# A change to a kernel

A Trainium2 kernel in raw Bass. Each change is traced through the code before it is run; then its result is given, and at the end why.

## The inputs

From the reference program:

~~~python
kernel_name = 'mk_decoder_postln_d1_seqx_r8_e7f242'
~~~

The reference program's inputs, by name, type and shape:

~~~text
x: float32 [32, 128, 128]
ctx_1024: float32 [32, 77, 128]
L0_attn_Wq: float32 [128, 128]
L0_attn_bq: float32 [128]
L0_attn_Wk: float32 [128, 128]
L0_attn_bk: float32 [128]
L0_attn_Wv: float32 [128, 128]
L0_attn_bv: float32 [128]
L0_attn_Wo: float32 [128, 128]
L0_attn_bo: float32 [128]
L0_xattn_W_Q: float32 [16, 128, 64]
L0_xattn_W_K: float32 [16, 128, 64]
L0_xattn_W_V: float32 [16, 128, 64]
L0_xattn_W_O: float32 [1024, 128]
L0_ffn_Wr: float32 [128, 8]
L0_ffn_W1: float32 [8, 128, 512]
L0_ffn_b1: float32 [8, 512]
L0_ffn_W2: float32 [8, 512, 128]
L0_ffn_b2: float32 [8, 128]
~~~

## The kernel

This version passes the check below. Parts that the changes do not touch are left out, as marked.

~~~python
from collections import namedtuple
from contextlib import ExitStack
import concourse.bass as bass
from concourse import mybir
ALU = mybir.AluOpType
ACT = mybir.ActivationFunctionType
AX = mybir.AxisListType
F32 = mybir.dt.float32
F32R = mybir.dt.float32r
BF16 = mybir.dt.bfloat16
I32 = mybir.dt.int32
P = 128
B = 32
PAIRS = B // 2
KEYS = 77
HEADS = 16
DK = 64
HK = HEADS * KEYS
CH = -(-HK // P)
HKP = CH * P
# ... lines 21 to 30 stand in the diff
ROW = P + E
RING_BANKS = 4
PHASES = 4
KEYS_MAIN = 64
KEYS_REST = KEYS - KEYS_MAIN
REST = 8 * KEYS_REST
# ... lines 37 to 88 left out
TOKENS = B * P
TOPK = max(4, -(-2 * TOKENS // E))
SB = TOPK // P
# ... lines 92 to 109 left out
def bank_of(at, name):
    return SLOT[at.first % PHASES][name] % RING_BANKS
# ... lines 112 to 114 left out
    bank = bank_of(at, name)
# ... lines 116 to 125 left out
def wait(eng, sem, count):
    if isinstance(count, int) and count <= 0:
        return
    eng.wait_ge(sem, count)
# ... lines 130 to 134 left out
    def at(p, first, nth, turn=None):
# ... lines 136 to 143 left out
def decoder_layer(nc, x, ctx_1024, ctx_rest, WqWkWo, Wv, bqkv, bo, W_Q, W_K, W_V, W_O, Wr, W1, b1, W2, b2, out):
    ctx = ExitStack()
    with ctx:
        def sb(name, shape, dt=F32):
            return ctx.enter_context(nc.sbuf_tensor(name, shape, dt))
        def sem(name):
            return ctx.enter_context(nc.semaphore(name))
        PS = ctx.enter_context(nc.psum_tensor("PS", [P, 8, 512], F32))
        ring = [PS[:, 3 + k, :] for k in range(RING_BANKS)]
        small = PS[:, 7, :]
        ident = sb("ident", [P, P])
# ... lines 155 to 157 left out
        brow = sb("brow", [1, P])
# ... lines 159 to 172 stand in the diff
            halves = [part(f"heads_{k}", [P, 2 * HEADS, P], F32R) for k in ("hi", "lo")]
# ... lines 174 to 209 stand in the diff
        landed = shared3[:, FC * TOPK:FC * TOPK + TOKENS].rearrange("p (b d) -> p b d", b=B)
        VO = [t.rearrange("p (e c d) -> p e c d", e=2, c=CH)
              for t in (VOeven[:, :], shared1[:, 0:2 * HKP])]
# ... lines 213 to 222 stand in the diff
        crcp = sb("crcp", [P, 2, HEADS])
# ... lines 224 to 229 left out
        gates = sb("gates", [P, B, E])
# ... lines 231 to 238 stand in the diff
        passed = sb("passed", [P, 3 + 4])
        npassed = sb("npassed", [P, 1])
        nextpat = sb("nextpat", [P, 4], I32)
# ... lines 242 to 245 left out
        thr8 = sb("thr8", [E, E])
        thrb = sb("thrb", [P, E])
        before = sb("before", [P, P], BF16)
# ... lines 249 to 267 stand in the diff
        mvf = sb("mvf", [P, B, 2])
# ... lines 269 to 277 stand in the diff
        wv_in = sem("wv_in")
        small_in = sem("small_in")
        route_in = sem("route_in")
# ... lines 281 to 287 left out
        free = [sem(f"ring_free{k}") for k in range(RING_BANKS)]
# ... lines 289 to 333 left out
        w2_in = sem("w2_in")
# ... lines 335 to 341 stand in the diff
        group_done = sem("group_done")
# ... lines 343 to 356 left out
        idx_done = sem("idx_done")
        gathered = [[sem(f"gathered{b}_{h}") for h in range(SB)] for b in range(3)]
        xeT_full = sem("xeT_full")
        xeT_done = sem("xeT_done")
        hid_full = sem("hid_full")
        hid_done = sem("hid_done")
        ye_full = sem("ye_full")
        ye_added = sem("ye_added")
# ... lines 365 to 370 stand in the diff
        fin_full = sem("fin_full")
# ... lines 372 to 384 left out
        def ring_wait_full(eng, at, name):
            wait(eng, full[bank_of(at, name)], fills_before(at, name) + 1)
        def ring_wait_copied(eng, at, name):
            wait(eng, free[bank_of(at, name)], fills_before(at, name) + 1)
        def last_divided(eng, half, done):
            h, n = HEADS // 2 * half, HEADS // 2
            for at_pn, a, b in ((h * KEYS_MAIN, 0, KEYS_MAIN), (HEADS * KEYS_MAIN + h * KEYS_REST, KEYS_MAIN, KEYS)):
                eng.tensor_tensor(
                    pn[:, 1, at_pn:at_pn + n * (b - a)].rearrange("p (h k) -> p h k", h=n),
                    pc[:, 1, :].rearrange("p (h k) -> p h k", h=HEADS)[:, h:h + n, a:b],
# ... lines 395 to 402 stand in the diff
        FOLD = SETUP.index(("fold", 0))
# ... lines 404 to 448 left out
        def _(sp):
# ... lines 450 to 501 left out
            def step(at):
# ... lines 503 to 517 left out
                if runs("cross", first):
                    clear(p)
# ... lines 520 to 527 stand in the diff
# ... lines 528 to 530 left out
            sp.dma_start(w1[:, :, :], W1[:, 0:LISTED, :]).then_inc(w1_in, 16)
            sp.dma_start(w2[:, :, :, :], W2[:, 0:LISTED, :, :]).then_inc(w2_in, 16)
            sp.dma_start(b2b[:, :, :].rearrange("p e d -> p (e d)"),
                         b2.rearrange("(a e) d -> a (e d)", a=1).to_broadcast([P, E * P])).then_inc(b2b_in, 16)
# ... lines 535 to 547 left out
            for c in range(B // 4):
# ... lines 549 to 552 left out
                sp.dma_start(out[:, 4 * c:4 * c + 4, :],
# ... lines 554 to 567 stand in the diff
            pool.memset(ones[:, :], 1.0).then_inc(consts, 1)
            pool.wait_ge(consts, 1)
            pool.affine_select(out=ident[:, :], in_=ident[:, :], compare_op=ALU.not_equal, fill=1.0,
# ... lines 571 to 593 left out
            def step(at):
                p, first, nth, turn = at
# ... lines 596 to 601 stand in the diff
                    wait(pool, x_in[1 - parity], 16 * (nth + 1))
                    for e in range(2):
                        i = pool.tensor_tensor(xbo[:, e, :], xin[1 - parity][:, e, :], wvo[:, 1, 0:P], ALU.add)
# ... lines 605 to 637 left out
                if prep:
                    wait(pool, var1, p + 2)
                    pool.tensor_tensor(rs1[:, :], ve1[:, :], mhalf[:, :], ALU.pow).then_inc(rstd1, 1)
# ... lines 641 to 644 left out
                elif cross:
# ... lines 646 to 660 stand in the diff
            def scatter(e):
# ... lines 662 to 680 stand in the diff
                                   mhalf[:, 0:1].to_broadcast([P, 4]), ALU.pow).then_inc(fin_rstd, 1)
        @block.scalar
        def _(act):
            act.dma_start(brow[:, 0:P], bo.rearrange("(a n) -> a n", a=1)).then_inc(small_in, 16)
            act.dma_start(bcol[:, :], bqkv).then_inc(small_in, 16)
            act.dma_start(wr[:, :], Wr).then_inc(route_in, 16)
# ... lines 687 to 700 left out
            def copy(at, name, dst, src):
                ring_wait_full(act, at, name)
                act.activation(dst, src, ACT.Copy).then_inc(free[bank_of(at, name)], 1)
            def step(at):
                p, first, nth, turn = at
                parity, phase = first % 2, first % PHASES
                def bank(name):
                    return ring[bank_of(at, name)]
# ... lines 709 to 812 left out
                if cross:
                    cross_pT(0)
# ... lines 815 to 821 stand in the diff
# ... lines 822 to 844 left out
            def copy_rows(e, h):
                act.wait_ge(xeT_full, 2 * e + h + 1)
                act.activation(xeT[:, 512 * h:512 * h + 512], PS[:, 3 + h, :], ACT.Copy).then_inc(xeT_done, 1)
            def gelu(k, h, c, bias):
# ... lines 849 to 882 stand in the diff
# ... lines 883 to 912 left out
            def link(i):
                links[0] += 1
                i.then_inc(chain, 1)
                dve.wait_ge(chain, links[0])
# ... lines 917 to 930 left out
            def step(at):
# ... lines 932 to 956 left out
                def last_shifted(k):
# ... lines 958 to 962 left out
                    dve.tensor_tensor(last_part(k, pc[:, 1, :]), s, cmax[:, 1, h].unsqueeze(2).to_broadcast([P, HEADS // 2, KEYS]),
                                      ALU.subtract).then_inc(last_sub, 1)
                def last_sums(k):
                    h = slice(HEADS // 2 * k, HEADS // 2 * (k + 1))
# ... lines 967 to 972 stand in the diff
                    dve.tensor_tensor(r2[:, e, :], ring[bank_of(at, name)][:, 0:P], x1[par][:, e, :],
                                      ALU.add).then_inc(free[bank_of(at, name)], 1)
                    ring_wait_copied(dve, at, name)
                    dve.bn_stats(st2[:, e, :], r2[:, e, :]).then_inc(ln2_steps, 1)
# ... lines 977 to 1003 left out
                def copy(name, dst, src):
                    ring_wait_full(dve, at, name)
                    dve.tensor_copy(dst, src).then_inc(free[bank_of(at, name)], 1)
# ... lines 1007 to 1076 left out
                if post:
# ... lines 1078 to 1083 stand in the diff
                if first == 0:
                    halves_of(at, ("VO first", 3), copy_half)
# ... lines 1086 to 1091 stand in the diff
                    dve.wait_ge(last_rcp, 2)
# ... lines 1093 to 1160 left out
            def make_idx(e):
                dve.wait_ge(list_full, e + 1)
# ... lines 1163 to 1179 stand in the diff
                dve.wait_ge(ye_full, 2 * e + h + 1)
                y = PS[:, 1 + h, :].rearrange("p (s d) -> p s d", d=P)
                dve.tensor_tensor(y, y, b2b[:, e:e + 1, :].to_broadcast([P, 4, P]), ALU.add).then_inc(ye_added, 1)
                dve.wait_ge(ye_added, 2 * e + h + 1)
                for s in range(4 * h, 4 * h + 4):
                    dve.wait_ge(gathered[e % 3][s], 16 * (e // 3 + 1))
                dve.tensor_tensor(ye[:, e % 2, 4 * h:4 * h + 4, :], y,
# ... lines 1187 to 1204 stand in the diff
                if e == 0 and first == 0:
                    dve.wait_ge(fin_x, 16)
                if added[0]:
                    dve.wait_ge(dense_added, added[0])
                for c in range(first, last):
                    dve.wait_ge(landed_in[c], 16 * (e + 1))
                    if e:
# ... lines 1212 to 1229 stand in the diff
                if e + 3 < LISTED:
                    make_idx(e + 3)
                if e >= 2:
                    add_landed(e - 2, 0, B // 8)
# ... lines 1234 to 1257 stand in the diff
                link(i)
                dve.tensor_scalar(vef[:, 4 * c:4 * c + 4], mvf[:, 4 * c:4 * c + 4, 1:2].rearrange("p b a -> p (b a)"), EPS,
# ... lines 1260 to 1268 stand in the diff
        def _(pe):
            pe.wait_ge(consts, 2)
            def keep_warm(n, bank=7):
                for _ in range(n):
# ... lines 1273 to 1278 stand in the diff
                    if SETUP_BANK[earlier] == SETUP_BANK[k]:
                        setup_wait_copied(pe, earlier)
                        break
                bank = PS[:, SETUP_BANK[k], :]
# ... lines 1283 to 1288 left out
                else:
# ... lines 1290 to 1294 left out
                    lo = DK * (g % 2)
# ... lines 1296 to 1301 left out
            def step(at):
                p, first, nth, turn = at
                parity, phase = first % 2, first % PHASES
                def unit(name):
                    ring_wait_free(pe, at, name)
# ... lines 1307 to 1316 stand in the diff
                        name = ("A", h)
                        done(products(unit(name)[:, 0:4 * KEYS],
                                      ((MT[0][:, h, :], hi), (MT[0][:, h, :], lo), (MT[1][:, h, :], hi))), name)
                def values(name):
                    kind, u = name
                    hi, lo = [t[:, 0 if kind == "VO first" else values_pair(at), :] for t in cmain]
# ... lines 1323 to 1351 left out
                def cross_out(e, par):
                    name = ("AV2", e)
                    bank = unit(name)
                    for c in range(CH):
# ... lines 1356 to 1360 left out
                        i = pe.matmul(bank[:, 0:P], pT[0:rows, e, c * P:(c + 1) * P], VO[par][0:rows, e, c, :],
                                      start=(c == 0), stop=(c == CH - 1))
# ... lines 1363 to 1372 stand in the diff
                    wait(pe, self_free, 3 * (p + 1))
# ... lines 1374 to 1511 left out
            def fold_queries():
# ... lines 1513 to 1517 left out
                pe.matmul(small[:, P + 2:P + 3], wT[:, 0, :], bcol[:, 1:2], start=True, stop=True).then_inc(qk_full, 1)
            fold_queries()
            attention_steps(pe, step)
            for k in range(RING_BANKS):
# ... lines 1522 to 1554 stand in the diff
            for g in range(2):
# ... lines 1556 to 1562 stand in the diff
            for r in range(ROUNDS):
# ... lines 1564 to 1570 stand in the diff
                pe.wait_ge(taken_done, 1 if a == 0 else 2)
                t = taken[:, a:z, :, :].rearrange("p e a b -> p (e a b)")
# ... lines 1573 to 1590 left out
            def transpose_rows(e, h):
                if e:
                    pe.wait_ge(xeT_done, 2 * (e - 1) + h + 1)
                for s in range(4):
                    pe.wait_ge(gathered[e % 3][4 * h + s], 16 * (e // 3 + 1))
                    i = pe.transpose(PS[:, 3 + h, s * P:(s + 1) * P], xg[:, e % 3, 4 * h + s, 0:P], ident[:, :])
                i.then_inc(xeT_full, 1)
            def hidden(e, h):
                pe.wait_ge(xeT_done, 2 * e + h + 1)
                for c in range(FC):
                    k = hidden_before(e) + FC * h + c
                    pe.wait_ge(hid_done, k - len(HID_BANKS) + 1)
# ... lines 1603 to 1632 stand in the diff
            make_list(1)
            dense(FC * 2 * IN_ROUTING - done_so_far[0])
# ... lines 1635 to 1637 left out
            for e in range(LISTED):
                hidden(e, 0)
# ... lines 1640 to 1677 stand in the diff
# ... lines 1678 to 1714 left out
~~~

## The check

Each version is built for the chip and then run in the instruction-level simulator with its race detector on. The run must end, and the outputs must be finite and agree with the reference within bounds. A version can fail by a data race, a semaphore race, a deadlock, NaN or inf, wrong values, a read of memory that it has not written, or a refusal by the build. The simulator fills memory that was never written with NaN and refuses most reads of bytes that still belong to an earlier tile.

## Change 1, to the kernel above

~~~diff
--- before.py
+++ after.py
@@ -21,10 +21,13 @@
 E = 8
 F = 512
 FC = F // P
-LISTED = E - 1
-DENSE = E - 1
-GROUPS_OF_FOUR = B // 4
-IN_ROUTING = 6
+LISTED = E - 2
+DENSES = E - LISTED
+PARTS = DENSES * B // 4
+IN_ROUTING = 8
+BETWEEN = {1: IN_ROUTING, 3: IN_ROUTING + 1}
+AT_END = IN_ROUTING + len(BETWEEN)
+KEPT = 8
 EPS = 1e-5
 SELF_SCALE = -1.0 / 8.0
 CROSS_SCALE = 1.0 / 8.0
@@ -159,14 +162,20 @@
         bcol = sb("bcol", [P, 3])
         wqk = sb("wqk", [P, P])
         bqk = sb("bqk", [P, 2])
-        shared1 = sb("shared1", [P, 3 * SB * ROW])
-        xg = shared1[:, :].rearrange("p (b s n) -> p b s n", b=3, s=SB)
+        shared1 = sb("shared1", [P, 2 * HKP + DENSES * F])
+        xg = shared1[:, 0:3 * SB * ROW].rearrange("p (b s n) -> p b s n", b=3, s=SB)
+        w1d_raw = shared1[:, 2 * HKP:2 * HKP + DENSES * F].rearrange("p (d f) -> p d f", d=DENSES)
         with ExitStack() as set_up_only:
             won = set_up_only.enter_context(nc.sbuf_tensor("won", [P, HEADS // 2, P], F32))
             wheadsT = set_up_only.enter_context(nc.sbuf_tensor("wheadsT", [P, 3, HEADS // 2, P], F32))
-        xall = sb("xall", [P, B, P])
+        xall_hi = sb("xall_hi", [P, B, P], F32R)
         wT = sb("wT", [P, 3, P])
         wvo = sb("wvo", [P, 2, P + 1])
+        xall_lo = sb("xall_lo", [P, B, P], F32R)
+        xall = [xall_hi, xall_lo]
+        wr = sb("wr", [P, E])
+        wrs = [sb(f"wr_{k}", [P, E], F32R) for k in ("hi", "lo")]
+        b1T = sb("b1T", [P, E * FC])
         with ExitStack() as attention:
             def part(name, shape, dt=F32):
                 return attention.enter_context(nc.sbuf_tensor(name, shape, dt))
@@ -174,36 +183,40 @@
             cT = [part(f"cT_{k}", [P, 4 * KEYS], F32R) for k in ("hi", "lo")]
             cmain = [part(f"cmain_{k}", [P, 2, 2 * KEYS_MAIN], F32R) for k in ("hi", "lo")]
             VOeven = part("VOeven", [P, 2 * HKP])
+            xboth = [part(f"xboth{k}", [P, 2, 2, P]) for k in range(2)]
+            xin = [t[:, 0, :, :] for t in xboth]
+            xT = [t[:, 1, :, :] for t in xboth]
+            cin = part("cin", [P, 4 * KEYS])
+            crin = part("crin", [P, REST])
+            crest = [part(f"crest_{k}", [P, REST], F32R) for k in ("hi", "lo")]
+            stage = part("stage", [REST, 2, 4 * P])
+            xbo = part("xbo", [P, 2, P])
+            qT = part("qT", [P, 2, P])
+            vs = part("vs", [P, 2, P + 1])
+            skey = part("skey", [P, 2])
+            smin = part("smin", [P, 2])
+            pself = part("pself", [P, 2, P])
+            ssum = part("ssum", [P, 2])
+            srcp = part("srcp", [P, 2])
+            pselfT = part("pselfT", [P, 2, P])
+            st1 = part("st1", [P, 2, 6])
+            mv1 = part("mv1", [P, 2, 2])
+            ve1 = part("ve1", [P, 2])
+            rs1 = part("rs1", [P, 2])
+            x1 = [part(f"x1_{k}", [P, 2, P]) for k in range(2)]
+            x1T = part("x1T", [P, 2, P])
         MT = [t[:, 0:HEADS, :] for t in halves]
         NN = [t[:, HEADS:2 * HEADS, :] for t in halves]
         fin = sb("fin", [P, B, P])
         w1 = sb("w1", [P, LISTED, F])
         w2 = sb("w2", [P, LISTED, FC, P])
         b2b = sb("b2b", [P, E, P])
-        wr = sb("wr", [P, E])
-        b1T = sb("b1T", [P, E * FC])
-        xboth = [sb(f"xboth{k}", [P, 2, 2, P]) for k in range(2)]
-        xin = [t[:, 0, :, :] for t in xboth]
-        xT = [t[:, 1, :, :] for t in xboth]
-        cin = sb("cin", [P, 4 * KEYS])
-        crin = sb("crin", [P, REST])
-        crest = [sb(f"crest_{k}", [P, REST], F32R) for k in ("hi", "lo")]
-        stage = sb("stage", [REST, 2, 4 * P])
-        xbo = sb("xbo", [P, 2, P])
-        qT = sb("qT", [P, 2, P])
-        vs = sb("vs", [P, 2, P + 1])
-        skey = sb("skey", [P, 2])
-        smin = sb("smin", [P, 2])
-        pself = sb("pself", [P, 2, P])
-        ssum = sb("ssum", [P, 2])
-        srcp = sb("srcp", [P, 2])
-        pselfT = sb("pselfT", [P, 2, P])
-        st1 = sb("st1", [P, 2, 6])
-        mv1 = sb("mv1", [P, 2, 2])
-        ve1 = sb("ve1", [P, 2])
-        rs1 = sb("rs1", [P, 2])
-        x1 = [sb(f"x1_{k}", [P, 2, P]) for k in range(2)]
-        x1T = sb("x1T", [P, 2, P])
+        yd = sb("yd", [P, KEPT, 4 * P])
+        slot = sb("slot", [P, E, 2, B])
+        taken = sb("taken", [P, E, 2, B], BF16)
+        above = sb("above", [P, 3, 2 * P], BF16)
+        gatesT = sb("gatesT", [P, 2 * P])
+        slothi = sb("slothi", [P, E, B], I32)
         shared3 = sb("shared3", [P, FC * TOPK + TOKENS])
         A = shared3[:, 0:6 * HK].rearrange("p (b n) -> p b n", b=6)
         hid = shared3[:, 0:FC * TOPK].rearrange("p (c t) -> p c t", c=FC)
@@ -213,10 +226,19 @@
         pc = sb("pc", [P, 2, HK])
         onehot = pc[:, :, :].rearrange("p e n -> p (e n)")[:, 0:B * P // 2].bitcast(BF16).rearrange(
             "p (b s) -> p b s", b=B)
+        pc_flat = pc[:, :, :].rearrange("p e n -> p (e n)")
+        hot8 = pc_flat[:, B * P // 2:B * P // 2 + B * SB // 2].bitcast(BF16).rearrange("p (b s) -> p b s", b=B)
+        tokens = pc_flat[:, B * P // 2 + B * SB // 2:B * P // 2 + 3 * B * SB // 2].bitcast(BF16).rearrange(
+            "p (b s a) -> p b s a", b=B, a=2)
         pn = sb("pn", [P, 2, HKP])
+        pn_flat = pn[:, :, :].rearrange("p e n -> p (e n)")
+        sloti, slotlo = [pn_flat[:, 2 * TOPK + E * B * k:2 * TOPK + E * B * (k + 1)].bitcast(I32).rearrange(
+            "p (e b) -> p e b", e=E) for k in range(2)]
         ye = pn[:, :, :].rearrange("p e n -> p (e n)")[:, 0:2 * TOPK].rearrange("p (b s d) -> p b s d", b=2, s=SB)
         pT = sb("pT", [P, 2, HKP])
         xeT = pT[:, 0, 0:TOPK]
+        totals = pT[:, 1, 0:2 * E * B]
+        slot2 = pT[:, 1, 2 * E * B:4 * E * B].rearrange("p (e a b) -> p e a b", e=E, a=2)
         first_rest = pT[0:REST, 1, 0:8 * P].rearrange("p (u n) -> p u n", u=2)
         cmax = sb("cmax", [P, 2, HEADS])
         csum = sb("csum", [P, 2, HEADS])
@@ -231,8 +253,6 @@
         gmax = sb("gmax", [P, B])
         gsum = sb("gsum", [P, B])
         grcp = sb("grcp", [P, B])
-        gatesT = sb("gatesT", [P, 2 * P])
-        above = sb("above", [P, 3, 2 * P], BF16)
         count = sb("count", [P, 2, 3 + 4], BF16)
         group = sb("group", [P, P], BF16)
         groupi = sb("groupi", [P, P], I32)
@@ -249,19 +269,10 @@
         beforef = sb("beforef", [P, P])
         onesb = sb("onesb", [P, P], BF16)
         keep = sb("keep", [P, E, 2 * B])
-        taken = sb("taken", [P, E, 2, B], BF16)
-        totals = sb("totals", [P, 2 * E * B])
-        slot = sb("slot", [P, E, 2, B])
-        slot2 = sb("slot2", [P, E, 2, B])
-        sloti = sb("sloti", [P, E, B], I32)
-        slotlo = sb("slotlo", [P, E, B], I32)
-        slothi = sb("slothi", [P, E, B], I32)
         iota = sb("iota", [P, P], I32)
         iotab = sb("iotab", [P, B], I32)
         iotap = sb("iotap", [P, 1], I32)
         pcol = sb("pcol", [P, 1])
-        hot8 = sb("hot8", [P, B, SB], BF16)
-        tokens = sb("tokens", [P, B, SB, 2], BF16)
         idx = sb("idx", [P, E, SB], I32)
         zeros = sb("zeros", [P, 2 * P])
         stf = sb("stf", [P, B, 6])
@@ -269,9 +280,9 @@
         vef = sb("vef", [P, B])
         rsf = sb("rsf", [P, B])
         nmf = sb("nmf", [P, B])
-        w1d = sb("w1d", [P, F])
-        w2d = sb("w2d", [P, FC, P])
-        weight = sb("weight", [P, B])
+        w1d = [sb(f"w1d_{k}", [P, DENSES, F], F32R) for k in ("hi", "lo")]
+        w2d = sb("w2d", [P, DENSES, FC, P])
+        weight = sb("weight", [P, DENSES, B])
         self_in = sem("self_in")
         heads_in = [sem(f"heads_in{k}") for k in range(3)]
         wo_in = sem("wo_in")
@@ -335,7 +346,11 @@
         g_sub = sem("g_sub")
         g_exp = sem("g_exp")
         gates_done = sem("gates_done")
-        wd_in = sem("wd_in")
+        w1d_in = sem("w1d_in")
+        w2d_in = sem("w2d_in")
+        w1d_split = sem("w1d_split")
+        wr_split = sem("wr_split")
+        x2T_hi = sem("x2T_hi")
         dense_full = sem("dense_full")
         dense_out = sem("dense_out")
         dense_added = sem("dense_added")
@@ -365,6 +380,8 @@
         ye_done = sem("ye_done")
         cleared = sem("cleared")
         scattered = [sem(f"scattered{k}") for k in range(2)]
+        last_added = sem("last_added")
+        last_bias_added = sem("last_bias_added")
         fin_x = sem("fin_x")
         landed_in = [sem(f"landed_in{c}") for c in range(B // 4)]
         landed_added = sem("landed_added")
@@ -395,8 +412,9 @@
                     crcp[:, 1, h:h + n].unsqueeze(2).to_broadcast([P, n, b - a]), ALU.mult).then_inc(done, 1)
         HID_BANKS = (5, 6)
         def hidden_before(e):
-            return FC * IN_ROUTING + 2 * FC * e + FC * sum(e > k for k in TAIL)
-        TAIL = {1: IN_ROUTING, 2: IN_ROUTING + 1}
+            return FC * IN_ROUTING + 2 * FC * e + FC * sum(e > k for k in BETWEEN)
+        def end_hidden(u):
+            return hidden_before(LISTED) + FC * (u - AT_END)
         CONSTS = 21
         SETUP = [("fold", 0)] + [("M", g) for g in range(4)] + [("N", g) for g in range(4)]
         SETUP_BANK = [0, 1, 2, 0, 1, 2, 0, 1, 2]
@@ -520,8 +538,8 @@
                 if runs("post", first):
                     store(p - 1, 1 - parity)
                 if first == PAIRS - 3:
-                    sp.dma_start(w1d[:, :], W1[:, DENSE, :]).then_inc(wd_in, 16)
-                    sp.dma_start(w2d[:, :, :], W2[:, DENSE, :, :]).then_inc(wd_in, 16)
+                    sp.dma_start(w1d_raw, W1[:, LISTED:E, :]).then_inc(w1d_in, 16)
+                    sp.dma_start(w2d[:, :, :, :], W2[:, LISTED:E, :, :]).then_inc(w2d_in, 16)
                 if runs("rest 1", first):
                     store_rest(at, 0)
                 if runs("rest 2", first):
@@ -554,14 +572,6 @@
                              fin[:, 4 * c:4 * c + 4, :]).then_inc(out_done, 16)
             sp.wait_ge(gates_stored, 16)
             sp.wait_ge(out_done, 16 * (B // 4))
-        def sum_of(b):
-            return PS[:, b // 4, b % 4 * P:(b % 4 + 1) * P]
-        def blocks_through(e, n):
-            return 2 * e + 1 + (n if e == LISTED - 1 else n // 4)
-        def y_bank(e, h, s):
-            if e == LISTED - 1:
-                return PS[:, (1, 2, 3, 4)[s], h * P:(h + 1) * P]
-            return PS[:, 1 + h, s * P:(s + 1) * P]
         @block.gpsimd
         def _(pool):
             pool.memset(ident[:, :], 0.0).then_inc(consts, 1)
@@ -596,6 +606,10 @@
                 parity = first % 2
                 prep, cross = runs("prep", first), runs("cross", first)
                 if first == -1:
+                    pool.wait_ge(route_in, 16 * 2)
+                    pool.tensor_copy(wrs[0][:, :], wr[:, :]).then_inc(wr_split, 1)
+                    pool.wait_ge(wr_split, 1)
+                    pool.tensor_tensor(wrs[1][:, :], wr[:, :], wrs[0][:, :].bitcast(F32), ALU.subtract).then_inc(wr_split, 1)
                     setup_wait_copied(pool, FOLD)
                     pool.wait_ge(qk_done, 3)
                 if prep:
@@ -646,15 +660,20 @@
                     divided(1)
                     second_power(p, 0)
             attention_steps(pool, step)
-            def gather(e, first=0, end=SB):
+            pool.wait_ge(w1d_in, 16)
+            pool.tensor_copy(w1d[0][:, :, :], w1d_raw).then_inc(w1d_split, 1)
+            pool.wait_ge(w1d_split, 1)
+            pool.tensor_tensor(w1d[1][:, :, :], w1d_raw, w1d[0][:, :, :].bitcast(F32), ALU.subtract).then_inc(w1d_split, 1)
+            def gather(e):
                 pool.wait_ge(idx_done, e + 1)
                 if e == 0:
+                    pool.wait_ge(w1d_split, 2)
                     pool.wait_ge(gates_stored, 16)
                     for k in range(2):
                         pool.wait_ge(stored[k], 16 * PAIRS // 2)
                 if e >= 3:
                     pool.wait_ge(ye_done, 2 * (e - 2))
-                for h in range(first, end):
+                for h in range(SB):
                     pool.indirect_dma_start(xg[:, e % 3, h, :], None, table,
                                             bass.IndirectOffsetOnAxis(ap=idx[:, e, h:h + 1], axis=0)
                                             ).then_inc(gathered[e % 3][h], 16)
@@ -662,19 +681,15 @@
                 if e == 0:
                     pool.wait_ge(cleared, 16 * LISTED * PAIRS)
                 for h in range(SB):
-                    pool.wait_ge(ye_done, blocks_through(e, h))
+                    pool.wait_ge(ye_done, 2 * e + 1 + h // (SB // 2))
                     pool.indirect_dma_start(spread[e], bass.IndirectOffsetOnAxis(ap=idx[:, e, h:h + 1], axis=0),
                                             ye[:, e % 2, h, :], None).then_inc(scattered[e % 2], 16)
             gather(0)
             gather(1)
             for e in range(LISTED):
-                if e + 2 < LISTED - 1:
+                if e + 2 < LISTED:
                     gather(e + 2)
-                elif e + 2 == LISTED - 1:
-                    gather(LISTED - 1, 0, SB - 2)
                 scatter(e)
-                if e + 2 == LISTED - 1:
-                    gather(LISTED - 1, SB - 2, SB)
             for c in range(B // 4):
                 pool.wait_ge(fin_var, c + 1)
                 pool.tensor_tensor(rsf[:, 4 * c:4 * c + 4], vef[:, 4 * c:4 * c + 4],
@@ -815,7 +830,9 @@
                 if first == PAIRS - 1:
                     last_weights(1)
                 if post:
-                    copy(at, "x2T", xall[:, bass.ds(2 * (p - 1), 2), :].rearrange("p e t -> p (e t)"), bank("x2T")[:, 0:2 * P])
+                    ring_wait_full(act, at, "x2T")
+                    act.activation(xall[0][:, bass.ds(2 * (p - 1), 2), :].rearrange("p e t -> p (e t)"), bank("x2T")[:, 0:2 * P],
+                                   ACT.Copy).then_inc(x2T_hi, 1)
                 if cross and first < PAIRS - 1:
                     cross_exp(1)
                 if heads:
@@ -849,34 +866,40 @@
                 act.wait_ge(hid_full, k + 1)
                 act.activation(hid[:, c, 512 * h:512 * h + 512], PS[:, HID_BANKS[k % len(HID_BANKS)], :], ACT.Gelu,
                                bias=b1T[:, bias:bias + 1]).then_inc(hid_done, 1)
-            def dense_copy(g, h):
-                act.wait_ge(dense_full, g + 1)
-                act.activation(xall[:, 4 * g:4 * g + 4, :].rearrange("p b d -> p (b d)"), PS[:, 1 + h, :],
-                               ACT.Copy).then_inc(dense_out, 1)
-            for g in range(IN_ROUTING + 1):
-                if g < IN_ROUTING:
-                    for c in range(FC):
-                        gelu(FC * g + c, g % 2, c, FC * DENSE + c)
-                if g:
-                    dense_copy(g - 1, (g - 1) % 2)
+            def dense_copy(u, h):
+                act.wait_ge(dense_full, u + 1)
+                if u >= KEPT:
+                    act.wait_ge(dense_added, u - KEPT + 1)
+                act.activation(yd[:, u % KEPT, :], PS[:, 1 + h, :], ACT.Copy).then_inc(dense_out, 1)
+            def dense_gelus(k, u, h):
+                for c in range(FC):
+                    gelu(k + c, h, c, FC * (LISTED + u % DENSES) + c)
+            for u in range(IN_ROUTING + 1):
+                if u < IN_ROUTING:
+                    dense_gelus(FC * u, u, u % 2)
+                if u:
+                    dense_copy(u - 1, (u - 1) % 2)
             for e in range(LISTED):
                 copy_rows(e, 0)
-                if 0 < e < LISTED - 1:
+                if e:
                     copy_rows(e, 1)
                 for n in range(2 * FC):
                     h, c = divmod(n, FC)
-                    if e in (0, LISTED - 1) and n == FC:
+                    if e == 0 and n == FC:
                         copy_rows(e, 1)
-                    if n == FC and e - 1 in TAIL:
-                        dense_copy(TAIL[e - 1], 1)
+                    if n == FC and e - 1 in BETWEEN:
+                        dense_copy(BETWEEN[e - 1], 1)
                     gelu(hidden_before(e) + n, h, c, FC * e + c)
-                if e in TAIL:
-                    for c in range(FC):
-                        gelu(hidden_before(e) + 2 * FC + c, 1, c, FC * DENSE + c)
+                if e in BETWEEN:
+                    dense_gelus(hidden_before(e) + 2 * FC, BETWEEN[e], 1)
+            for u in range(AT_END, PARTS):
+                dense_gelus(end_hidden(u), u, u % 2)
+                if u > AT_END:
+                    dense_copy(u - 1, (u - 1) % 2)
             for c in range(B // 4 - 1):
                 act.wait_ge(fin_shifted, c + 1)
                 for b in range(4 * c, 4 * c + 4):
-                    act.activation(fin[:, b, :], sum_of(b), ACT.Identity, bias=nmf[:, b:b + 1],
+                    act.activation(fin[:, b, :], fin[:, b, :], ACT.Identity, bias=nmf[:, b:b + 1],
                                    scale=rsf[:, b:b + 1]).then_inc(fin_done, 1)
         @block.vector
         def _(dve):
@@ -967,6 +990,13 @@
                     dve.wait_ge(last_exp, k + 1)
                     link(dve.tensor_reduce(csum[:, 1, h], last_part(k, pc[:, 1, :]), AX.X, ALU.add))
                     dve.reciprocal(crcp[:, 1, h], csum[:, 1, h]).then_inc(last_rcp, 1)
+                def x2T_rest():
+                    wait(dve, x2T_hi, p)
+                    ring_wait_full(dve, at, "x2T")
+                    two = bass.ds(2 * (p - 1), 2)
+                    dve.tensor_tensor(xall[1][:, two, :].rearrange("p e t -> p (e t)"), ring[bank_of(at, "x2T")][:, 0:2 * P],
+                                      xall[0][:, two, :].rearrange("p e t -> p (e t)").bitcast(F32),
+                                      ALU.subtract).then_inc(free[bank_of(at, "x2T")], 1)
                 def second_stats(q, e, par):
                     name = ("AV2", e)
                     ring_wait_full(dve, at, name)
@@ -1078,6 +1108,7 @@
                     second_norm(p - 1, 1, 1 - parity, nth - 1)
                 if first == PAIRS:
                     gates_shifted(1)
+                    x2T_rest()
                     gates_divided(1)
                 if cross and first < PAIRS - 1:
                     cross_sub(1)
@@ -1086,6 +1117,8 @@
                     halves_of(at, ("VO", 1), copy_half)
                 if prep:
                     first_norm()
+                if post and cross:
+                    x2T_rest()
                 if first == PAIRS - 1:
                     last_sums(0)
                     last_sums(1)
@@ -1163,17 +1196,6 @@
                 with nc.allow_low_precision(reason="numbers of tokens are whole and below 2 ** 24"):
                     dve.tensor_reduce(idx[:, e, :], PS[:, 7, 0:2 * SB].rearrange("p (s a) -> p s a", a=2), AX.X,
                                       ALU.add).then_inc(idx_done, 1)
-            def last_results():
-                e = LISTED - 1
-                dve.wait_ge(scattered[e % 2], 16 * SB * (e // 2))
-                for n in range(SB):
-                    dve.wait_ge(ye_full, blocks_through(e, n))
-                    y = y_bank(e, n // 4, n % 4)
-                    dve.tensor_tensor(y, y, b2b[:, e, :], ALU.add).then_inc(ye_added, 1)
-                    dve.wait_ge(ye_added, blocks_through(e, n))
-                    dve.wait_ge(gathered[e % 3][n], 16 * (e // 3 + 1))
-                    dve.tensor_scalar(ye[:, e % 2, n, :], y, xg[:, e % 3, n, P + e:P + e + 1], None,
-                                      ALU.mult).then_inc(ye_done, 1)
             def results(e, h):
                 if e >= 2:
                     dve.wait_ge(scattered[e % 2], 16 * SB * (e // 2))
@@ -1187,18 +1209,23 @@
                                   xg[:, e % 3, 4 * h:4 * h + 4, P + e:P + e + 1].to_broadcast([P, 4, P]),
                                   ALU.mult).then_inc(ye_done, 1)
             added = [0]
-            def dense_add(g, landed_before):
-                if g == 0:
+            landed_adds = [0]
+            def dense_add(u):
+                g, d = divmod(u, DENSES)
+                if u == 0:
                     dve.wait_ge(fin_x, 16)
                     dve.wait_ge(b2b_in, 16)
-                dve.wait_ge(dense_out, g + 1)
-                if landed_before:
-                    dve.wait_ge(landed_added, landed_before)
-                four = xall[:, 4 * g:4 * g + 4, :]
-                link(dve.tensor_tensor(four, four, b2b[:, DENSE:DENSE + 1, :].to_broadcast([P, 4, P]), ALU.add))
-                for b in range(4 * g, 4 * g + 4):
-                    i = dve.scalar_tensor_tensor(out=fin[:, b, :], in0=xall[:, b, :], scalar=weight[:, b:b + 1],
-                                                 in1=fin[:, b, :], op0=ALU.mult, op1=ALU.add)
+                dve.wait_ge(dense_out, u + 1)
+                if landed_adds[0]:
+                    dve.wait_ge(landed_added, landed_adds[0])
+                if u:
+                    dve.wait_ge(dense_added, u)
+                kept = yd[:, u % KEPT, :].rearrange("p (b d) -> p b d", d=P)
+                link(dve.tensor_tensor(kept, kept, b2b[:, LISTED + d:LISTED + d + 1, :].to_broadcast([P, 4, P]), ALU.add))
+                for b in range(4):
+                    i = dve.scalar_tensor_tensor(out=fin[:, 4 * g + b, :], in0=kept[:, b, :],
+                                                 scalar=weight[:, d, 4 * g + b:4 * g + b + 1],
+                                                 in1=fin[:, 4 * g + b, :], op0=ALU.mult, op1=ALU.add)
                 i.then_inc(dense_added, 1)
                 added[0] += 1
             def add_landed(e, first, last):
@@ -1212,18 +1239,19 @@
                         dve.wait_ge(landed_added, B // 4 * (e - 1) + c + 1)
                     dve.tensor_tensor(fin[:, 4 * c:4 * c + 4, :], fin[:, 4 * c:4 * c + 4, :],
                                       landed[:, 4 * c:4 * c + 4, :], ALU.add).then_inc(landed_added, 1)
+                    landed_adds[0] += 1
             take(0, 1)
             slots(0, 1)
             one_hots(0)
             take(1, E)
             make_idx(0)
             slots(1, E)
-            link(dve.scalar_tensor_tensor(out=weight[:, :], in0=sloti[:, DENSE, :], scalar=float(TOPK),
-                                          in1=g[:, DENSE, :], op0=ALU.is_lt, op1=ALU.mult))
+            link(dve.scalar_tensor_tensor(out=weight[:, :, :], in0=sloti[:, LISTED:E, :], scalar=float(TOPK),
+                                          in1=g[:, LISTED:E, :], op0=ALU.is_lt, op1=ALU.mult))
             for e in range(1, 3):
                 one_hots(e)
                 make_idx(e)
-            for e in range(LISTED - 1):
+            for e in range(LISTED):
                 if e + 3 < LISTED:
                     one_hots(e + 3)
                 results(e, 0)
@@ -1234,24 +1262,21 @@
                 results(e, 1)
                 if e >= 2:
                     add_landed(e - 2, B // 8, B // 4)
-                if e < 2:
-                    for k in range(IN_ROUTING // 2 * e, IN_ROUTING // 2 * (e + 1)):
-                        dense_add(k, 0)
-                if e - 1 in TAIL:
-                    dense_add(TAIL[e - 1], B // 4 * (e - 1))
-            add_landed(LISTED - 3, 0, B // 4)
-            last_results()
-            add_landed(LISTED - 2, 0, B // 4)
+                for u in ((0, 1, 2), (3, 4, 5), (6, 7), (8,), (), (9,))[e]:
+                    dense_add(u)
             def fin_shift(c):
                 dve.wait_ge(fin_rstd, c + 1)
                 dve.scalar_tensor_tensor(out=nmf[:, 4 * c:4 * c + 4],
                                          in0=mvf[:, 4 * c:4 * c + 4, 0:1].rearrange("p b a -> p (b a)"), scalar=-1.0,
                                          in1=rsf[:, 4 * c:4 * c + 4], op0=ALU.mult, op1=ALU.mult).then_inc(fin_shifted, 1)
-            dve.wait_ge(landed_added, B // 4 * (LISTED - 1))
-            for c in range(B // 4):
-                dve.wait_ge(fin_full, c + 1)
+            def fin_stats(c):
+                dve.wait_ge(landed_added, B // 4 * (LISTED - 1) + c + 1)
+                if c < B // 4 - 1:
+                    dve.wait_ge(dense_added, DENSES * (c + 1))
                 for b in range(4 * c, 4 * c + 4):
-                    i = dve.bn_stats(stf[:, b, :], sum_of(b))
+                    if c == B // 4 - 1:
+                        dve.wait_ge(last_added, b - 4 * c + 1)
+                    i = dve.bn_stats(stf[:, b, :], fin[:, b, :])
                 link(i)
                 for b in range(4 * c, 4 * c + 4):
                     i = dve.bn_aggr(mvf[:, b, :], stf[:, b, :])
@@ -1260,9 +1285,39 @@
                                   None, ALU.add).then_inc(fin_var, 1)
                 if c:
                     fin_shift(c - 1)
+            def last_bias():
+                dve.wait_ge(dense_added, PARTS - 1)
+                for b in range(B - 4, B):
+                    dve.scalar_tensor_tensor(out=fin[:, b, :], in0=b2b[:, E - 1, :], scalar=weight[:, DENSES - 1, b:b + 1],
+                                             in1=fin[:, b, :], op0=ALU.mult, op1=ALU.add).then_inc(last_bias_added, 1)
+            def last_add():
+                for s in range(4):
+                    b = B - 4 + s
+                    dve.wait_ge(dense_full, PARTS + s)
+                    dve.wait_ge(last_bias_added, s + 1)
+                    dve.scalar_tensor_tensor(out=fin[:, b, :], in0=PS[:, 1 + (PARTS - 1) % 2, s * P:(s + 1) * P],
+                                             scalar=weight[:, DENSES - 1, b:b + 1], in1=fin[:, b, :],
+                                             op0=ALU.mult, op1=ALU.add).then_inc(last_added, 1)
+            add_landed(LISTED - 2, 0, B // 4)
+            dense_add(10)
+            dense_add(11)
+            dense_add(12)
+            add_landed(LISTED - 1, 0, B // 4)
+            fin_stats(0)
+            fin_stats(1)
+            dense_add(13)
+            fin_stats(2)
+            fin_stats(3)
+            fin_stats(4)
+            fin_stats(5)
+            dense_add(14)
+            last_bias()
+            fin_stats(6)
+            last_add()
+            fin_stats(7)
             dve.wait_ge(fin_rstd, B // 4)
             for b in range(B - 4, B):
-                i = dve.tensor_scalar(fin[:, b, :], sum_of(b), mvf[:, b, 0:1], rsf[:, b:b + 1],
+                i = dve.tensor_scalar(fin[:, b, :], fin[:, b, :], mvf[:, b, 0:1], rsf[:, b:b + 1],
                                       ALU.subtract, ALU.mult)
             i.then_inc(fin_dve, 1)
         @block.tensor
@@ -1273,6 +1328,10 @@
                     pe.matmul(PS[:, bank, 0:P], ones[:, :], ones[:, :], start=True, stop=True)
             keep_warm(WARM)
             pe.wait_ge(consts, 4)
+            def products(bank, pairs):
+                for n, (a, b) in enumerate(pairs):
+                    i = pe.matmul(bank, a, b, start=(n == 0), stop=(n == len(pairs) - 1))
+                return i
             def set_up_unit(k):
                 kind, g = SETUP[k]
                 for earlier in range(k - 1, -1, -1):
@@ -1307,10 +1366,6 @@
                     return ring[bank_of(at, name)]
                 def done(i, name):
                     i.then_inc(full[bank_of(at, name)], 1)
-                def products(bank, pairs):
-                    for n, (a, b) in enumerate(pairs):
-                        i = pe.matmul(bank, a, b, start=(n == 0), stop=(n == len(pairs) - 1))
-                    return i
                 def heads(which):
                     hi, lo = [t[:, :] for t in cT]
                     for h in which:
@@ -1363,10 +1418,12 @@
                     done(i, name)
                 def router(a, z):
                     if a == 0:
+                        pe.wait_ge(wr_split, 2)
                         ring_wait_copied(pe, step_before(at), "x2T")
                         pe.wait_ge(self_free, 3 * PAIRS)
                     for b in range(a, z):
-                        i = pe.matmul(small[:, b * E:(b + 1) * E], xall[:, b, :], wr[:, :], start=True, stop=True)
+                        i = products(small[:, b * E:(b + 1) * E], ((xall[0][:, b, :], wrs[0][:, :]), (xall[0][:, b, :], wrs[1][:, :]),
+                                                                   (xall[1][:, b, :], wrs[0][:, :])))
                     if z in (16, B - 4, B):
                         i.then_inc(logits_full, 1)
                 def self_scores():
@@ -1522,33 +1579,35 @@
                 n = sum(runs(stage, q) for q in range(-2, PAIRS + 1) for j, (_, stage) in enumerate(UNITS[q % PHASES])
                         if j % RING_BANKS == k)
                 pe.wait_ge(free[k], n)
-            def dense_hidden(k, g, h, c):
+            def dense_hidden(k, u, c):
+                g, d = divmod(u, DENSES)
                 if k >= len(HID_BANKS):
                     pe.wait_ge(hid_done, k - len(HID_BANKS) + 1)
-                pe.matmul(PS[:, HID_BANKS[k % len(HID_BANKS)], :], w1d[:, c * P:(c + 1) * P],
-                          xall[:, 4 * g:4 * g + 4, :].rearrange("p b t -> p (b t)"), start=True, stop=True).then_inc(hid_full, 1)
-            def dense_result(k, g, h, s):
+                w_hi, w_lo = [t[:, d, c * P:(c + 1) * P] for t in w1d]
+                x_hi, x_lo = [t[:, 4 * g:4 * g + 4, :].rearrange("p b t -> p (b t)") for t in xall]
+                products(PS[:, HID_BANKS[k % len(HID_BANKS)], :],
+                         ((w_hi, x_hi), (w_lo, x_hi), (w_hi, x_lo))).then_inc(hid_full, 1)
+            def dense_result(k, u, h, s):
                 if s == 0:
-                    pe.wait_ge(hid_done, k)
-                    if g >= 2:
-                        pe.wait_ge(dense_out, g - 1)
+                    pe.wait_ge(hid_done, k + FC)
                 for c in range(FC):
                     i = pe.matmul(PS[:, 1 + h, s * P:(s + 1) * P], hid[:, c, 512 * h + s * P:512 * h + (s + 1) * P],
-                                  w2d[:, c, :], start=(c == 0), stop=(c == FC - 1))
-                if s == 3:
+                                  w2d[:, u % DENSES, c, :], start=(c == 0), stop=(c == FC - 1))
+                if s == 3 or u == PARTS - 1:
                     i.then_inc(dense_full, 1)
             done_so_far = [0]
             def dense(n):
                 for k in range(done_so_far[0], done_so_far[0] + n):
-                    g, j = divmod(k - FC, 2 * FC)
+                    u, j = divmod(k - FC, 2 * FC)
                     if k < FC:
-                        dense_hidden(k, 0, 0, k)
-                    elif g == IN_ROUTING - 1:
-                        dense_result(FC * (g + 1), g, g % 2, j)
-                    elif j % 2 == 0:
-                        dense_hidden(FC * (g + 1) + j // 2, g + 1, (g + 1) % 2, j // 2)
+                        dense_hidden(k, 0, k)
+                    elif u < IN_ROUTING - 1 and j % 2 == 0:
+                        dense_hidden(FC * (u + 1) + j // 2, u + 1, j // 2)
                     else:
-                        dense_result(FC * (g + 1), g, g % 2, j // 2)
+                        s = j if u == IN_ROUTING - 1 else j // 2
+                        if s == 0 and u >= 2:
+                            pe.wait_ge(dense_out, u - 1)
+                        dense_result(FC * u, u, u % 2, s)
                 done_so_far[0] += n
             pe.wait_ge(consts, CONSTS)
             pe.wait_ge(gates_done, 3)
@@ -1556,7 +1615,8 @@
                 i = pe.transpose(PS[:, 0, g * P:(g + 1) * P],
                                  gates[:, B // 2 * g:B // 2 * (g + 1), :].rearrange("p b e -> p (b e)"), ident[:, :])
             i.then_inc(gatesT_full, 1)
-            pe.wait_ge(wd_in, 16 * 2)
+            pe.wait_ge(w1d_split, 2)
+            pe.wait_ge(w2d_in, 16)
             dense(2)
             pe.wait_ge(group_done, 1)
             pe.wait_ge(columns_done, 1)
@@ -1564,7 +1624,7 @@
                 pe.wait_ge(counted, r + 1)
                 pe.matmul(PS[:, 0, 3 * P:3 * P + 7], group[:, :], count[:, r % 2, :], start=True, stop=True).then_inc(summed, 1)
                 if r < ROUNDS - 1:
-                    dense(2)
+                    dense(2 + r % 2)
             pe.wait_ge(thr8_done, 1)
             pe.matmul(PS[:, 0, 3 * P + 8:3 * P + 8 + E], ones[0:E, :], thr8[:, :], start=True, stop=True).then_inc(thrb_full, 1)
             def prefix(a, z):
@@ -1603,30 +1663,18 @@
                     pe.matmul(PS[:, HID_BANKS[k % len(HID_BANKS)], :], w1[:, e, c * P:(c + 1) * P], xeT[:, 512 * h:512 * h + 512],
                               start=True, stop=True).then_inc(hid_full, 1)
             def second_layer(e, h):
-                if e < LISTED - 1:
-                    pe.wait_ge(hid_done, hidden_before(e) + FC * (h + 1))
-                if e == LISTED - 1:
-                    pe.wait_ge(ye_done, 2 * e)
-                elif e:
+                pe.wait_ge(hid_done, hidden_before(e) + FC * (h + 1))
+                if e:
                     pe.wait_ge(ye_done, 2 * (e - 1) + h + 1)
-                if e == 0:
+                else:
                     pe.wait_ge(dense_out, IN_ROUTING - 1 + h)
-                if e - 1 in TAIL and h:
-                    pe.wait_ge(dense_out, TAIL[e - 1] + 1)
+                if e - 1 in BETWEEN and h:
+                    pe.wait_ge(dense_out, BETWEEN[e - 1] + 1)
                 for s in range(4):
-                    if e == LISTED - 1 and h:
-                        pe.wait_ge(ye_done, blocks_through(e, s))
-                    if e == LISTED - 1 and s == 2:
-                        pe.wait_ge(xeT_done, 2 * (e + 1))
                     for c in range(FC):
-                        if e == LISTED - 1 and s == 0:
-                            pe.wait_ge(hid_done, hidden_before(e) + FC * h + c + 1)
-                        i = pe.matmul(y_bank(e, h, s), hid[:, c, (4 * h + s) * P:(4 * h + s + 1) * P],
+                        i = pe.matmul(PS[:, 1 + h, s * P:(s + 1) * P], hid[:, c, (4 * h + s) * P:(4 * h + s + 1) * P],
                                       w2[:, e, c, :], start=(c == 0), stop=(c == FC - 1))
-                    if e == LISTED - 1:
-                        i.then_inc(ye_full, 1)
-                if e < LISTED - 1:
-                    i.then_inc(ye_full, 1)
+                i.then_inc(ye_full, 1)
             make_list(0)
             prefix(1, E)
             dense(7)
@@ -1640,38 +1688,33 @@
                 if e == 0:
                     transpose_rows(0, 1)
                     make_list(2)
-                if e - 1 in TAIL:
+                if e - 1 in BETWEEN:
                     pe.wait_ge(ye_done, 2 * e)
                     for s in range(4):
-                        dense_result(hidden_before(e), TAIL[e - 1], 1, s)
-                if e < LISTED - 1:
-                    hidden(e, 1)
-                    second_layer(e, 0)
-                else:
-                    transpose_rows(e, 1)
-                    second_layer(e, 0)
-                    hidden(e, 1)
+                        dense_result(hidden_before(e) - FC, BETWEEN[e - 1], 1, s)
+                hidden(e, 1)
+                second_layer(e, 0)
                 if e + 1 < LISTED:
                     transpose_rows(e + 1, 0)
-                if e + 1 < LISTED - 1:
                     transpose_rows(e + 1, 1)
+                else:
+                    for c in range(FC):
+                        dense_hidden(end_hidden(AT_END) + c, AT_END, c)
                 if e + 3 < LISTED:
                     make_list(e + 3)
                 second_layer(e, 1)
-                if e in TAIL:
+                if e in BETWEEN:
                     for c in range(FC):
-                        dense_hidden(hidden_before(e) + 2 * FC + c, TAIL[e], 1, c)
-            pe.wait_ge(hid_done, hidden_before(LISTED - 1) + 2 * FC)
-            pe.wait_ge(idx_done, LISTED)
-            pe.wait_ge(ye_done, blocks_through(LISTED - 1, SB - 1))
-            for c in range(B // 4):
-                pe.wait_ge(landed_added, B // 4 * (LISTED - 2) + c + 1)
-                pe.matmul(PS[:, c, :], ident[:, :], fin[:, 4 * c:4 * c + 4, :].rearrange("p b d -> p (b d)"),
-                          start=True, stop=False)
-            for c in range(B // 4):
-                pe.wait_ge(landed_in[c], 16 * LISTED)
-                pe.matmul(PS[:, c, :], ident[:, :], landed[:, 4 * c:4 * c + 4, :].rearrange("p b d -> p (b d)"),
-                          start=False, stop=True).then_inc(fin_full, 1)
+                        dense_hidden(hidden_before(e) + 2 * FC + c, BETWEEN[e], c)
+            for u in range(AT_END, PARTS):
+                if u < AT_END + 2:
+                    pe.wait_ge(ye_done, 2 * (LISTED - 1) + u % 2 + 1)
+                else:
+                    pe.wait_ge(dense_out, u - 1)
+                for n in range(FC):
+                    if u + 1 < PARTS:
+                        dense_hidden(end_hidden(u + 1) + n, u + 1, n)
+                    dense_result(end_hidden(u), u, u % 2, n)
 def laid_out(inputs):
     import numpy as _np
     a = {name: _np.asarray(value) for name, value in inputs.items()}
~~~

### Trace

1. The diff, hunk by hunk.
- Constants: LISTED 6, DENSES 2, PARTS 16, IN_ROUTING 8, BETWEEN {1: 8, 3: 9}, AT_END 10, KEPT 8. Also HK 1232, HKP 1280, TOPK 1024, SB 8, ROW 136, FC 4.
- SBUF: `shared1` grows and holds `w1d_raw`. `xall` becomes a hi/lo F32R pair. `wrs`, `yd` and a hi/lo `w1d` are added. The attention tiles move into the `attention` scope.
- `hot8` and `tokens` alias `pc`; `sloti` and `slotlo` alias `pn`; `totals` and `slot2` alias `pT[:, 1]`.
- New semaphores: `w1d_in`, `w2d_in`, `w1d_split`, `wr_split`, `x2T_hi`, `last_added`, `last_bias_added`.
- `hidden_before` uses BETWEEN; `end_hidden` is new.
- SP loads `w1d_raw` and `w2d` at `first == 13`. `sum_of`, `y_bank` and `blocks_through` are removed.
- Pool splits `wr` and `w1d`; gather and scatter become uniform.
- ACT: x2T hi copy, `dense_copy` into `yd`, end loop, final norm in place on `fin`.
- DVE: `x2T_rest`, new `dense_add`, `fin_stats`, `last_bias`, `last_add`.
- PE: three-product router and `dense_hidden`, new tail; the identity matmuls and `fin_full` go.

2. Aliases, in floats per partition. `shared1` is 2560 + 1024 = 3584. `xg` is 0:3264, VO is 0:2560, `w1d_raw` is 2560:3584. The load misses VO but overlaps `xg`. Does gather(0) overwrite it early? Before its DMAs it runs `pool.wait_ge(w1d_split, 2)`, after both reads of `w1d_raw`; later gathers follow on Pool. In `pc` (2464): `onehot` 0:2048, `hot8` 2048:2176, `tokens` 2176:2432. In `pn`: `ye` 0:2048, `sloti` 2048:2304, `slotlo` 2304:2560, an exact fit. `xeT` lies in `pT[:, 0]`, `totals` and `slot2` in `pT[:, 1, 0:1024]`. All disjoint and in bounds. The lines that write `hot8`, `tokens`, `sloti` and `totals` are left out.

3. Space, in bytes per partition. Before the scope: `ident`, `brow`, `wqk` 1536, `shared1` 14336, `xall` 32768, `wT` 1536, `wvo` 1032, small tiles about 250, giving about 51.4 KB. After the scope: `fin` 16384, `w1` 12288, `w2` 12288, `b2b` 4096, `yd` 16384, `slot` 2048, `taken` 1024, `above` 1536, `gatesT` 1024, `slothi` 1024, total 68096. The attention scope: `halves` 32768, `cT` 2464, `cmain` 2048, `VOeven` 10240, `xboth` 4096, `cin` 1232, `crin` and `crest` 1248, `stage` 4096, the rest about 8300, total about 66.5 KB plus one omitted line. Then `shared3` 32768, `pc` 9856, `pn` and `pT` 20480, `w1d` 8192, `w2d` 4096, small tiles about 9 KB. The printed sum is near 204 KB against about 212,992 usable; the omitted allocations prevent a closer total.

4. Tiles that now alias attention tiles: `yd`, `slot`, `taken`, `above`, `gatesT`, `slothi`, and the tail of `b2b`. The first `yd` write waits `dense_full` 1, which follows PE's `gates_done` 3 and the waits on every `free[k]`. `xall_hi`, `wT`, `wvo` and part of `xall_lo` cover `won` and `wheadsT`; `wr`, `wrs` and `b1T` start past the 16 KiB released there, so the early `wr` load is clear. The waits before SP's `w1`, `w2`, `b2b` loads are left out.

5. x2T. ACT waits on the full bank and increments `x2T_hi`; at trip p the count reaches p. DVE runs `wait(dve, x2T_hi, p)`, so the two PSUM reads of that bank never overlap, and DVE alone frees it. It is called once per post step: `post and cross`, or `first == PAIRS`. In the last step `gates_shifted(1)` precedes `x2T_rest()`, and `gates_divided(1)` follows. With `logits_full` increments at z = 16, 28, 32, a stage needing only z = 28 does not need the last x2T (rows 30, 31). The bodies of `gates_shifted` and `gates_divided` and the router's calls are left out, so no cycle is shown.

6. F32R operands. Writers are ACT Copy, DVE subtract and Pool copy or subtract, none a DMA. The Trainium skill's DMA page states that a float32r DMA destination casts, and the raw loads go to F32 tiles. DVE takes one PSUM tensor input. Pool touches SBUF only and waits `wr_split` 1 and `w1d_split` 1 between its two instructions. `route_in` 32 assumes two loads on it; only the `wr` load is printed.

7. Hidden counter. Routing takes k = 0..31. `hidden_before`: 32, 40, 52, 60, 72, 80; BETWEEN parts use 48..51 and 68..71; `end_hidden(10)` = 88 and part 15 ends at 111. PE order at e = 5: 80..87, then 88..91, then `second_layer(5, 1)`. ACT's order is the same. The gelus for 88..91 write `hid` half 0; `hid_full` 89 comes from a matmul after `second_layer(5, 0)`, and the Trainium skill's PSUM page states that matmuls complete in program order. The gelus of part 11 write half 1 behind `second_layer(5, 1)` likewise.

8. `dense()` totals 64 items: 4 + 7·8 + 4. Item 60 gives u = 7, s = j = 0..3. `dense(2 + r % 2)` only shifts the split, and the last call takes `64 - done`; ROUNDS is left out. `dense_result(4u, …)` waits `hid_done` 4u + 4 and, for u ≥ 2, `dense_out` u − 1, the copy of part u − 2 on the same bank.

9. BETWEEN part 8. PE at e = 2 waits `ye_done` 4 (bank 2 read by results(1, 1)) and `hid_done` 52. ACT's `dense_copy(8, 1)` waits `dense_added` 1, issued after results(0, 1). Copy 9 waits `dense_added` 2. `second_layer(2, 1)` waits `dense_out` 9 and `second_layer(4, 1)` waits 10. DVE's dense_add(8) at e = 3 and dense_add(9) at e = 5 come after those copies; no cycle forms.

10. Tail on banks 1 and 2. u = 10 writes bank 1 after `ye_done` 11; u = 11 bank 2 after 12; u = 12..15 after `dense_out` 11..14. ACT copies 10..14 need `dense_added` 3..7, met by e = 2. `dense_full` is 15 after u = 14, then 16..19 for s = 0..3 of u = 15.

11. `last_add`. It reads `PS[:, 2, s*P:(s+1)*P]` after `dense_full` 16 + s. After s = 0 PE still has 12 matmuls into columns 128:512 of bank 2, with no wait: for u = 15 `dense_hidden` is skipped and `hid_done` is awaited only at s = 0. Can DVE read block 0 while PE writes block 1 of the same bank? DVE's waits are `dense_full` 16 and `last_bias_added` 1. Earlier DVE waits reach at most `dense_out` 15, which implies `dense_full` 15. `landed_in` depends on scatters, not on u = 15. Nothing orders the read after PE's s = 1..3 writes. The Trainium skill's PSUM page states that a TensorE write and a VectorE read on one bank × quadrant collide even at disjoint columns. The removed `y_bank` put each s on its own bank (1, 2, 3, 4), with `pe.wait_ge(ye_done, blocks_through(e, s))`; the new code has neither. The conflict stands for s = 0, 1, 2.

12. `fin` ordering. fin_stats(c) needs `dense_added` 2(c + 1): c = 6 needs 14, present. c = 7 waits `last_added`. `last_bias` waits 15. `landed_added` 41 + c follows add_landed(5). The removed `idx_done` wait guarded bank 7, which the tail no longer writes.

13. Weighing. Counts, banks and aliases close in steps 2 and 5 to 10; space is tight but under the limit on printed lines. Step 11 leaves an unordered PE write and DVE read on bank 2. The bytes are disjoint, and DVE may arrive late, so a detector that goes by bytes or by actual overlap could let it through. The missing order itself does not depend on schedule. The forecast is a PSUM bank conflict, with a pass as the next most likely outcome.

Verdict before the run: it fails with a data race (chance of passing: 36 in 100).

### Result

The version failed with a data race.

~~~text
PsumBankConflict: PSUM bank conflict (core 0): DVE READ(PS) and the earlier PE WRITE(PS) both use PSUM bank 2, partitions 0-31, and nothing orders them: the earlier instruction is PE instruction #2665 and engine DVE is only synchronized with PE instructions through #2653.
Prior Instruction I-6907 :  PE Matmult out=[dt.float32@PS_set+1408:[[4096, 128], [1, 128]]] in=[dt.float32@w2d_set+896:[[1024, 128], [1, 128]], dt.float32@shared3_set+3968:[[8192, 128], [1, 128]]] start_tensor_calc=False stop_tensor_calc=True tile_size=(128, 128) tile_position=(0, 0)  update:S[dense_full]++1
Current Instruction I-3939 : DVE TensorScalarPtr wait:S[last_bias_added]>=1 out=[dt.float32@fin_set+3584:[[4096, 128], [1, 128]]] in=[dt.float32@PS_set+1024:[[4096, 128], [1, 128]], dt.float32@weight_set+60:[[64, 128], [1, 1]], dt.float32@fin_set+3584:[[4096, 128], [1, 128]]] op0=AluOpType.mult reverse0=False op1=AluOpType.add reverse1=False apply_transpose=False is_tensor_scalar_addr=False is_scalar_tensor_tensor=True is_tensor_tensor_scan=False negate_second_output=False  update:S[last_added]++1
~~~

## Trying a fix

Step 11 found this. DVE I-3939 reads `PS` from 1024, block 0; PE I-6907, #2665, writes from 1408, block 3. DVE knows PE only through #2653, twelve matmuls earlier. Giving each block its own bank, 2 to 5, keeps the adds block by block.

~~~diff
--- before.py
+++ after.py
@@ -1296,5 +1296,5 @@
                     dve.wait_ge(dense_full, PARTS + s)
                     dve.wait_ge(last_bias_added, s + 1)
-                    dve.scalar_tensor_tensor(out=fin[:, b, :], in0=PS[:, 1 + (PARTS - 1) % 2, s * P:(s + 1) * P],
+                    dve.scalar_tensor_tensor(out=fin[:, b, :], in0=PS[:, 1 + (PARTS - 1) % 2 + s, s * P:(s + 1) * P],
                                              scalar=weight[:, DENSES - 1, b:b + 1], in1=fin[:, b, :],
                                              op0=ALU.mult, op1=ALU.add).then_inc(last_added, 1)
@@ -1592,5 +1592,6 @@
                     pe.wait_ge(hid_done, k + FC)
                 for c in range(FC):
-                    i = pe.matmul(PS[:, 1 + h, s * P:(s + 1) * P], hid[:, c, 512 * h + s * P:512 * h + (s + 1) * P],
+                    i = pe.matmul(PS[:, 1 + h + (s if u == PARTS - 1 else 0), s * P:(s + 1) * P],
+                                  hid[:, c, 512 * h + s * P:512 * h + (s + 1) * P],
                                   w2d[:, u % DENSES, c, :], start=(c == 0), stop=(c == FC - 1))
                 if s == 3 or u == PARTS - 1:
~~~

Each `dense_full` increment now releases a bank that PE writes no more. Bank 2 is free by `dense_out` 14, banks 3 and 4 by `xeT_done` 12 in `hidden(5, 1)`, bank 5 by the `hid_done` 112 wait before block 0. No count or space changes. The reported read comes near the end of the DVE stream, so little remains to surface beyond `fin_stats(7)` and the output stores; a second fault there is the main risk. Chance of passing: 88 in 100.

The patched version passed the check.

The run confirms the bank-by-bank order in the simulator; the patched version was not run on a chip. The patch cures the fault, adds no wait and gives up neither the early adds nor any part of the change. The forecast's "Each `dense_full` increment now releases a bank that PE writes no more" is false for increments 1 to 14, whose banks PE writes again; it holds for 15 to 19.

## Why change 1 failed

The deciding rule is in the Trainium skill's "PSUM — Partial Sum Buffer": order two engines by bank × quadrant, not by address. Before the change, `y_bank` gave each s of the last listed expert its own bank. A chip is exposed to the fault too: if the accesses overlap, that page gives `PSUM_COLLISION` and wrong reads. Whether they overlap there is not run.

The trace in hindsight. The forecast was right. Step 11 decided it, with the true cause and the true count of 12 matmuls.

Step 3, "plus one omitted line", is false: the only line between those hunks is the printed `halves`.

Step 4, "`wT`, `wvo` and part of `xall_lo` cover `won` and `wheadsT`", is false: those hold 4096 + 12288 = 16384 bytes, which `xall_hi` fills alone. By the same printed sizes, step 4's listing of `slothi` among the tiles that alias attention tiles is not supported: 67072 bytes of tiles come before it, and the attention tiles total 66504.

Steps 3 and 4 guessed the allocator's placement; steps 2, 4, 5, 6 and 8 rested on left-out lines.

The message settles step 13's doubt: the check goes by bank and by missing order, not by bytes or overlap. The patched version leaves the allocations, aliases, x2T and `route_in` unchanged, which closes those doubts in the simulator only.

To carry over. When a change makes PE signal after each block of a PSUM result so that a reader can start early, check that PE does not write that block's bank × quadrant again until it has waited for the reader; otherwise the reader must wait for PE's last write there. Disjoint columns of one bank do not separate two engines.
